# A change to a kernel

A Trainium2 kernel in raw Bass. Each change is traced through the code before it is run; then its result is given, and at the end why.

## The inputs

From the reference program:

~~~python
kernel_name = 'mk_decoder_postln_d2_seqx_r8_e0ef51'
~~~

The reference program's inputs, by name, type and shape:

~~~text
x: float32 [32, 128, 128]
ctx_768: float32 [32, 128, 96]
mask_BxS2_bf1: bool [32, 128]
mask_BxS_bk0: bool [32, 128]
L0_attn_w_rms_mix: float32 [128]
L0_attn_Wg: float32 [128, 128]
L0_attn_bg: float32 [128]
L0_attn_Wv: float32 [128, 128]
L0_attn_bv: float32 [128]
L0_attn_Wd: float32 [128, 128]
L0_attn_bd: float32 [128]
L0_attn_w_rms_attn: float32 [128]
L0_attn_Wqkv: float32 [384, 128]
L0_attn_Wo: float32 [128, 128]
L0_attn_w_rms_ffn: float32 [128]
L0_attn_Wgate: float32 [512, 128]
L0_attn_Wup: float32 [512, 128]
L0_attn_Wout: float32 [128, 512]
L0_xattn_Wq: float32 [128, 128]
L0_xattn_Wk: float32 [96, 128]
L0_xattn_Wv: float32 [96, 128]
L0_xattn_Wo: float32 [128, 128]
L0_ffn_w1: float32 [512, 128]
L0_ffn_b1: float32 [512]
L0_ffn_w2: float32 [128, 512]
L0_ffn_b2: float32 [128]
L1_attn_wq_conv: float32 [128, 1, 4]
L1_attn_bq_conv: float32 [128]
L1_attn_wk_conv: float32 [128, 1, 4]
L1_attn_bk_conv: float32 [128]
L1_attn_wv_conv: float32 [128, 1, 4]
L1_attn_bv_conv: float32 [128]
L1_attn_Wq: float32 [1024, 128]
L1_attn_bq: float32 [1024]
L1_attn_Wk: float32 [1024, 128]
L1_attn_bk: float32 [1024]
L1_attn_Wv: float32 [1024, 128]
L1_attn_bv: float32 [1024]
L1_attn_Wad: float32 [64, 128]
L1_attn_bad: float32 [64]
L1_attn_Wau: float32 [1024, 64]
L1_attn_bau: float32 [1024]
L1_attn_Wbeta: float32 [16, 128]
L1_attn_bbeta: float32 [16]
L1_attn_rms_w: float32 [16, 64]
L1_attn_Wgd: float32 [64, 128]
L1_attn_bgd: float32 [64]
L1_attn_Wgu: float32 [16, 64]
L1_attn_bgu: float32 [16]
L1_attn_Wo: float32 [128, 1024]
L1_attn_bo: float32 [128]
L1_xattn_Wq: float32 [128, 128]
L1_xattn_Wkv: float32 [256, 96]
L1_ffn_W_fc: float32 [512, 128]
L1_ffn_W_proj: float32 [128, 512]
~~~

## The kernel

This version passes the check below. Parts that the changes do not touch are left out, as marked.

~~~python
from contextlib import ExitStack
import numpy as np
import concourse.bass as bass
from concourse import mybir
F32 = mybir.dt.float32
BF16 = mybir.dt.bfloat16
U8 = mybir.dt.uint8
ALU = mybir.AluOpType
ACT = mybir.ActivationFunctionType
AX_X = mybir.AxisListType.X
P = 128
NB = 32
H = 16
DH = P // H
NU = 4
# ... lines 16 to 18 left out
FT = DFF // P
# ... lines 20 to 22 left out
LANES = 2
ROUNDS = NB // LANES
FIRST = 1
BIG = 2.0 ** 100
# ... lines 27 to 32 stand in the diff
        self.pe, self.act, self.dve, self.pool, self.loaded, self.stored = (
            [sem(f"{who}_{name}{s}") for s in range(LANES)]
            for who in ("pe_did", "act_did", "dve_did", "pool_did", "loaded", "stored"))
class Steps:
    def __init__(self, names):
        self.names = list(names)
        assert len(set(self.names)) == len(self.names), [n for n in names if self.names.count(n) > 1]
# ... lines 40 to 45 left out
    def upto(self, it, name):
        return it * len(self.names) + (FIRST + self.at[name])
    def before(self, it):
        return it * len(self.names) + FIRST
def attention_steps(a):
    units = range(NU)
# ... lines 52 to 65 left out
    for s, stage, back in slots:
# ... lines 67 to 69 left out
        before = eng.snap(it - 1)
        for s, stage, back in slots:
            advance(s, before if back else it, stage)
    for s, stage, back in slots:
# ... lines 74 to 76 left out
def decoder(nc, a):
    with ExitStack() as ctx:
# ... lines 79 to 85 left out
        ident = sb("ident", [P, P])
# ... lines 87 to 97 left out
        w_gate = sb("w_gate", [P, FT, P])
# ... lines 99 to 146 left out
        one = sb("one", [P, 1])
# ... lines 148 to 252 left out
            (b1, a["b1"]),
            (b2, a["b2"]),
# ... lines 255 to 266 stand in the diff
                if keymask:
                    pe.wait_ge(ph.dve[s], ph.DV.upto(it, "mask"))
                pe.wait_ge(ph.pool[s], ph.PO.upto(it, t + "Kbd"))
                for u in range(NU):
                    rows = slice(32 * u, 32 * u + 32)
                    last = mm(b[u][:, :], n.qT[rows, :], n.Kbd[rows, 0:HU, :], start=True, stop=not masked)
                    if not masked:
                        last.then_inc(ph.pe[s], ph.PE.step(s, f"{t}S{u}"))
                for u in range(NU):
                    if causal:
                        last = mm(b[u][:, :], ident_bf[:, :], causal_qk[:, :].unsqueeze(1).broadcast_to([P, HU, P]), start=False, stop=True)
                    if keymask:
                        last = mm(b[u][:, :], ones_bf[:, :], n.maskrow[:, :].unsqueeze(1).broadcast_to([P, HU, P]), start=False, stop=True)
                    if masked:
# ... lines 281 to 286 stand in the diff
                    last.then_inc(ph.pe[s], ph.PE.step(s, f"{t}T{u}"))
            if stage == t + "PV":
                for u in range(NU):
                    pe.wait_ge(ph.act[s], ph.AC.upto(it, f"{t}PT{u}"))
                    for j in range(HU):
                        last = mm(b[0][32 * j:32 * j + 32, u * P:(u + 1) * P], n.V[:, HU * u + j, :],
# ... lines 293 to 303 stand in the diff
            n, b = lane[s], lane[s].bank
            if stage == t + "qkv":
                act.wait_ge(ph.pe[s], ph.PE.upto(it, t + "qkv"))
                if t != "y":
                    act.activation(n.qT[:, :], b[0][:, 0:P], ACT.Copy).then_inc(ph.act[s], ph.AC.step(s, t + "q"))
                act.activation(n.V[:, :, 0:DH], b[2][:, 0:P].rearrange("p (h d) -> p h d", h=H), ACT.Copy)\
                    .then_inc(ph.act[s], ph.AC.step(s, t + "v"))
            for u in range(NU):
                if stage == f"{t}S{u}":
                    act.wait_ge(ph.dve[s], ph.DV.upto(it, f"{t}less{u}"))
# ... lines 314 to 317 left out
            if stage == t + "PV":
                act.wait_ge(ph.pe[s], ph.PE.upto(it, f"{t}PV{NU - 1}"))
                act.activation(n.OT[:, :], b[0][:, :], ACT.Copy).then_inc(ph.act[s], ph.AC.step(s, t + "O"))
            if stage == t + "AT" and t != "y":
                act.wait_ge(ph.pe[s], ph.PE.upto(it, t + "AT"))
                act.activation(n.AOT[:, :], b[2][:, 0:P], ACT.Copy).then_inc(ph.act[s], ph.AC.step(s, t + "AT"))
        def dve_attention(dve, ph, it, s, t, stage):
            n, b = lane[s], lane[s].bank
            if stage == t + "qkv":
                dve.wait_ge(ph.pe[s], ph.PE.upto(it, t + "qkv"))
                if t == "y":
                    dve.tensor_tensor(n.qT[:, :], b[0][:, 0:P], n.qmask[:, :], ALU.mult).then_inc(ph.dve[s], ph.DV.step(s, t + "q"))
                dve.tensor_copy(n.kT[:, :], b[1][:, 0:P]).then_inc(ph.dve[s], ph.DV.step(s, t + "k"))
            for u in range(NU):
                if stage == f"{t}S{u}":
                    dve.wait_ge(ph.pe[s], ph.PE.upto(it, f"{t}S{u}"))
# ... lines 334 to 336 left out
                    dve.tensor_tensor(n.zels[:, u, :].rearrange("p (h k) -> p h k", h=HU), scores,
                                      top.unsqueeze(2).broadcast_to([P, HU, P]), ALU.subtract).then_inc(ph.dve[s], ph.DV.step(s, f"{t}less{u}"))
            if stage == t + "norm":
                dve.wait_ge(ph.pe[s], ph.PE.upto(it, t + "OT"))
# ... lines 341 to 352 left out
        def ln_exp(act, ph, it, s, first, second, eps):
            n = lane[s]
            act.activation(n.lnv[:, :], n.bank[0][:, 0:P], ACT.Ln, bias=eps[:, 0:1]).then_inc(ph.act[s], ph.AC.step(s, first))
            act.wait_ge(ph.act[s], ph.AC.upto(it, first))
            act.activation(n.rstd[:, :], n.lnv[:, :], ACT.Exp, scale=-0.5).then_inc(ph.act[s], ph.AC.step(s, second))
        def sigmoid(act, ph, it, s, name, width):
            n = lane[s]
            act.activation(n.l[:, 0:width], n.e[:, 0:width], ACT.Ln, bias=one[:, 0:1]).then_inc(ph.act[s], ph.AC.step(s, name + "L"))
            act.wait_ge(ph.act[s], ph.AC.upto(it, name + "L"))
            act.activation(n.sg[:, 0:width], n.l[:, 0:width], ACT.Exp, scale=-1.0).then_inc(ph.act[s], ph.AC.step(s, name + "S"))
        s_pe, s_act, s_dve, s_pool = attention_steps("s")
        x_pe, x_act, x_dve, x_pool = attention_steps("x")
        ph = Part(sem, "a",
# ... lines 366 to 368 left out
            ["xn1", "zg", "zd", "zv", "th", "a", "xs", "scan", "x1", "xn2", *s_dve, "x2", "xn3", "zgate", "silu", "hidden",
                    "x3", "xr", "ln1", "mask", *x_dve, "xs2", "ln2", "top", "mx"],
# ... lines 371 to 377 left out
        pc = Part(sem, "c",
            ["h", "y", *norm_pe("a"), "mid", "gb", "al0", "al1", "Q0", "Q1", "cum0", "cum1", "K0", "K1", "ssq", "M", "KmT", "cdT", "cds", "V0", "V1",
             "T0", *SOLVE, "S", "Oi", "O0", "O1", "mo", "bc", "Wo1", *norm_pe("g"),
             *y_pe, *norm_pe("y"), "fc", "pj", *norm_pe("f")],
            ["hrelu", "yb", *norm_act("a"), "cE", "cL", "cS", "sE", "sL", "sS", "aE0", "aE1", "aL0", "aL1", "sqQ0", "Fp0", "Fm0", "Fp1", "Fm1", "sqQ1", "Qz1", "Qz0", "sqK0", "sqK1", "kL", "rk", "KmT", "cd", "cds",
             "T0", *[x for x in SOLVE if x != "A"],
             "sqO0", "sqO1", "oL", "oR", "fb", *norm_act("g"), *[x for x in y_act if x != "yq"], *norm_act("y"), "fr", *norm_act("f")],
# ... lines 385 to 391 stand in the diff
        w1_s, w2_s = lane[0].PT[:, 0, :].rearrange("p (t c) -> p t c", t=FT), lane[0].PT[:, 1, :].rearrange("p (t c) -> p t c", t=FT)
        w1_i, w2_i = lane[0].hq[:, :].rearrange("p (t c) -> p t c", t=FT), lane[1].hq[:, :].rearrange("p (t c) -> p t c", t=FT)
# ... lines 394 to 397 left out
        with nc.Block() as block:
            @block.sync
            def _(sp):
# ... lines 401 to 410 left out
            def _(pool):
# ... lines 412 to 421 left out
            def _(pe):
# ... lines 423 to 429 left out
            def _(dve):
                count = [0]
                def link(ins):
                    count[0] += 1
                    ins.then_inc(w_ready, 1)
                    dve.wait_ge(w_ready, count[0])
# ... lines 436 to 448 left out
                for w, ws, wi, s_w, n in ((w1_r, w1_s, w1_i, s_w1, FT), (w2_r, w2_s, w2_i, s_w2, 1)):
                    inv = lane[0].m[:, 0:n]
                    low = lane[0].m[:, 8:8 + n]
                    src = w if n == FT else w.rearrange("p t c -> p (t c)")
                    link(dve.tensor_reduce(s_w[:, :], src, AX_X, ALU.max))
                    link(dve.tensor_reduce(low, src, AX_X, ALU.min))
                    link(dve.scalar_tensor_tensor(s_w[:, :], low, -1.0, s_w[:, :], ALU.mult, ALU.max))
# ... lines 456 to 458 left out
                    link(dve.tensor_scalar(ws, ws, ROUND, -ROUND, ALU.add, ALU.add))
                    link(dve.tensor_scalar(wi, ws, -128.0, 127.0, ALU.max, ALU.min))
                assert count[0] == W_QUANTISED
                for k, w in ((0, w1_q), (1, w2_q)):
                    dve.wait_ge(w_turned, k + 1)
                    link(dve.tensor_copy(w[:, :, :].rearrange("p t c -> p (t c)"), lane[0].bank[k][:, 0:2 * P].bitcast(BF16)))
        PE, AC, DV, PO = ph.PE, ph.AC, ph.DV, ph.PO
        pe_did, act_did, dve_did, pool_did, loaded, stored = ph.pe, ph.act, ph.dve, ph.pool, ph.loaded, ph.stored
        STAGES = ("load", "rms1", "gdv", "gdvS", "rms2", *["s" + x for x in ATTENTION_STAGES], "sWo", "rms3", "ffn", "down", "ln1", "ln1v",
                  *["x" + x for x in ATTENTION_STAGES], "xWo", "ln2", "ln2v", "end")
        SLOTS = slots_of(STAGES, {
            "pe": (37, "010011110110101001001010101110010100001101011011010101001011001100011000110110001101",
                   "01"),
            "act": (38, "001101110101011010100000001100011001011110111100101010011101010000000011101010111001",
                   "11"),
            "dve": (35, "110101010111101101001010101001000010110101111001010101010011010110101100000001010101",
                   "01"),
            "pool": (41, "001101101010011110001101110010100000000010000010101110110100110110100101110111011001",
# ... lines 477 to 482 stand in the diff
                def load(s, q):
                    n = lane[s]
# ... lines 485 to 487 left out
                def store(s, it):
                    sp.wait_ge(dve_did[s], DV.upto(it, "ln2"))
# ... lines 490 to 504 left out
            def _(pool):
# ... lines 506 to 511 left out
            @block.tensor
            def _(pe):
                def advance(s, it, stage):
# ... lines 515 to 545 stand in the diff
                        last.then_inc(pe_did[s], PE.step(s, "gate"))
                        for j in range(FT):
# ... lines 548 to 578 stand in the diff
            @block.scalar
            def _(act):
                act.preload_act_table_set("natural_log_exp_and_others")
                def advance(s, it, stage):
                    n, b = lane[s], lane[s].bank
# ... lines 584 to 586 left out
                    elif stage == "rms1":
                        act.wait_ge(pe_did[s], PE.upto(it, "rms1"))
                        ln_exp(act, ph, it, s, "rms1l", "rms1", eps6)
                    elif stage == "gdv":
# ... lines 591 to 598 left out
                    elif stage == "rms2":
                        act.wait_ge(pe_did[s], PE.upto(it, "rms2"))
# ... lines 601 to 604 left out
                    elif stage == "rms3":
                        act.wait_ge(pe_did[s], PE.upto(it, "rms3"))
# ... lines 607 to 622 left out
            def _(dve):
                def advance(s, it, stage):
                    n, b = lane[s], lane[s].bank
                    def then(ins, name):
                        return ins.then_inc(dve_did[s], DV.step(s, name))
                    if stage == "rms1":
                        dve.wait_ge(loaded[s], 16 * IN_LOADS * (it + 1))
                        dve.wait_ge(act_did[s], AC.upto(it, "rms1"))
                        then(dve.scalar_tensor_tensor(n.xn[:, :], n.x0[:, :], w_rms[:, 0:1], n.rstd[:, :], ALU.mult, ALU.mult), "xn1")
                    elif stage == "gdv":
                        dve.wait_ge(pe_did[s], PE.upto(it, "gdv"))
# ... lines 634 to 646 left out
                    elif stage == "rms2":
                        dve.wait_ge(act_did[s], AC.upto(it, "rms2"))
                        then(dve.scalar_tensor_tensor(n.xn[:, :], n.x1[:, :], w_rms[:, 1:2], n.rstd[:, :], ALU.mult, ALU.mult), "xn2")
                    elif stage == "sWo":
                        dve.wait_ge(pe_did[s], PE.upto(it, "sWo"))
                        dve.wait_ge(stored[s], 16 * it + FIRST)
                        then(dve.tensor_tensor(n.x2[:, :], b[2][:, P:2 * P], n.x1[:, :], ALU.add), "x2")
                    elif stage == "rms3":
                        dve.wait_ge(act_did[s], AC.upto(it, "rms3"))
                        then(dve.scalar_tensor_tensor(n.xn[:, :], n.x2[:, :], w_rms[:, 2:3], n.rstd[:, :], ALU.mult, ALU.mult), "xn3")
                    elif stage == "ffn":
                        dve.wait_ge(pe_did[s], PE.upto(it, "gate"))
# ... lines 659 to 664 left out
                    elif stage == "down":
                        dve.wait_ge(pe_did[s], PE.upto(it, "down"))
# ... lines 667 to 671 left out
                        then(dve.tensor_tensor(n.x1[:, :], b[1][:, 0:P], n.rstd[:, :], ALU.mult), "ln1")
                        then(dve.tensor_scalar(n.maskrow[0:1, :], n.mask_u8[0:1, :], 1.0, BIG, ALU.subtract, ALU.mult), "mask")
                    elif stage == "xWo":
                        dve.wait_ge(pe_did[s], PE.upto(it, "xWo"))
                        then(dve.tensor_tensor(n.x3[:, :], b[2][:, P:2 * P], n.x1[:, :], ALU.add), "xs2")
                    elif stage == "ln2v":
                        dve.wait_ge(act_did[s], AC.upto(it, "ln2r"))
                        then(dve.tensor_tensor(n.x2[:, :], b[1][:, 0:P], n.rstd[:, :], ALU.mult), "ln2")
                        dve.wait_ge(dve_did[s], DV.upto(it, "ln2"))
# ... lines 681 to 686 left out
        GROUP = 4
# ... lines 688 to 692 left out
        with nc.Block() as block:
            @block.sync
            def _(sp):
                with sp.Fori(0, GROUNDS) as it:
                    for s, n in enumerate(lane):
                        first = sp.snap((it * LANES + s) * GROUP)
# ... lines 699 to 702 left out
                    for s, n in enumerate(lane):
                        first = sp.snap((it * LANES + s) * GROUP)
                        sp.wait_ge(qh.dve[s], qh.DV.upto(it, "xq"))
                        sp.sem_inc(waits_passed, 1)
                        sp.dma_start(xints[bass.ds(first, GROUP)].rearrange("b p c -> p b c"), n.xq[:, :, :]).then_inc(qh.stored[s], 16)
# ... lines 708 to 710 left out
            def _(pool):
# ... lines 712 to 714 left out
            def _(pe):
# ... lines 716 to 722 left out
            def _(dve):
                count = [0]
                def link(ins):
                    count[0] += 1
                    ins.then_inc(in_scale, 1)
                    dve.wait_ge(in_scale, count[0])
# ... lines 729 to 754 left out
        with nc.Block() as block:
            @block.gpsimd
            def _(pool):
# ... lines 758 to 760 left out
            def _(dve):
                count = [0]
                def link(ins):
                    count[0] += 1
                    ins.then_inc(hid_scale, 1)
                    dve.wait_ge(hid_scale, count[0])
# ... lines 767 to 769 left out
                link(dve.tensor_tensor(top, top, bias_1[:, :], ALU.add))
# ... lines 771 to 780 left out
                link(dve.tensor_scalar(bias_2[:, :], bias_2[:, :], ROUND, -ROUND, ALU.add, ALU.add))
                link(dve.tensor_tensor(bias_2[:, :], bias_2[:, :], s_2[:, :], ALU.mult))
        CSTAGES = ("h", "y", "lna", "lnav", "conv", "silu", "gate", "alpha", "Q", "F", "qk", "ssq", "M", "cd", "cds", "V", "T0", *SOLVE, "S", "O", "norm1", "bc", "Wo1", "lng", "lngv",
                   *["y" + x for x in ATTENTION_STAGES], "lny", "lnyv", "fc", "pj", "lnf", "lnfv")
        CSLOTS = slots_of(CSTAGES, {
            "pe": (42, "011100100101111100101001110010101010010011010010010011011010010101110101010111001100",
                   "0110100010010001010101111001"),
            "act": (39, "110110110001111101101100001110010101010100101001010010001110010110100111010110110100",
                   "1101100100010010001010110001"),
            "dve": (45, "010001011100111001001101001101100011001001000111101000101010110101010111010100101100",
                   "1100100000101010101110011111"),
            "pool": (49, "001110101011101001010001000100011010001011011100001101111100011011011010100010101001",
# ... lines 793 to 798 stand in the diff
                for p in (j, j + NP // 2):
                    for lo, hi in halves:
# ... lines 801 to 805 left out
        def with_identity(pool, it, s, k):
            n = lane[s]
            pool.tensor_tensor(n.TI[:, k % 2, :, :], (n.PT0, n.PT1)[k % 2][:, :, 1, :], unit[:, :].unsqueeze(1).broadcast_to([P, NP, DK]), ALU.add)\
# ... lines 809 to 814 stand in the diff
            else:
                pe.wait_ge(pc.act[s], pc.AC.upto(it, f"ln{t}sq"))
                mm(b[0][:, 0:P], mean[:, :], n.sq[:, :], start=True, stop=True).then_inc(pc.pe[s], pc.PE.step(s, f"ln{t}v"))
        def act_norm(act, it, s, t, stage):
            n, b = lane[s], lane[s].bank
# ... lines 820 to 825 left out
        with nc.Block() as block:
            @block.sync
            def _(sp):
# ... lines 829 to 834 left out
                def store(s, it):
                    sp.wait_ge(pc.dve[s], pc.DV.upto(it, "lnf"))
# ... lines 837 to 840 left out
                with sp.Fori(0, ROUNDS - 1) as it:
                    for s in range(LANES):
                        sp.wait_ge(pc.dve[s], pc.DV.upto(it, "lx"))
# ... lines 844 to 851 left out
            def _(pool):
                def advance(s, it, stage):
                    n = lane[s]
                    if stage == "T0":
                        pool.wait_ge(pc.act[s], pc.AC.upto(it, "T0"))
# ... lines 857 to 868 left out
            def _(pe):
                def advance(s, it, stage):
                    n, b = lane[s], lane[s].bank
                    def act_did(name):
                        pe.wait_ge(pc.act[s], pc.AC.upto(it, name))
                    def dve_did(name):
                        pe.wait_ge(pc.dve[s], pc.DV.upto(it, name))
                    def pair_out(p, first=0):
                        return b[first + p // 4][:, (p % 4) * P:(p % 4 + 1) * P]
                    def channels(w, k, src, first, name):
                        for i in range(2):
                            rows = slice(QR * (k + i), QR * (k + i + 1))
                            mm(b[first + i][:, :], bias3[rows, 4 * P:5 * P], of_pair[rows, :, :], start=True, stop=False, skip_group_check=True)
                        for i in range(2):
                            for p in range(4 * i, 4 * i + 4):
                                last = mm(pair_out(p, first), w[:, p, :], src, start=False, stop=True, skip_group_check=True)
                            last.then_inc(pc.pe[s], pc.PE.step(s, f"{name}{i}"))
# ... lines 886 to 896 stand in the diff
                        last.then_inc(pc.pe[s], pc.PE.step(s, "y"))
                    if stage == "lna":
                        pe_norm(pe, it, s, "a", "lna")
# ... lines 900 to 908 stand in the diff
                    if stage == "alpha":
                        for i in range(2):
# ... lines 911 to 930 left out
                    def solve_out(p, at, bank, col=0, width=DK):
                        first = (p % 4) * width + col
# ... lines 933 to 953 left out
                    if stage == "cd":
                        dve_did("dd")
                        xp(b[3][:, 2 * P:3 * P], n.ccdd[:, 0, :], ident[:, :])
                        xp(b[3][:, 3 * P:4 * P], n.ccdd[:, 1, :], ident[:, :]).then_inc(pc.pe[s], pc.PE.step(s, "cdT"))
                    if stage == "cds":
                        act_did("cd")
                        for hh, (lo, hi) in enumerate(halves):
                            mm(b[2][lo:hi, 2 * P:2 * P + 2 * NP], ident[:, 0:DK], n.cd[:, :, :, 2 * hh:2 * hh + 2], start=True, stop=True)
                            last = mm(b[2][lo:hi, 2 * P + 2 * NP:2 * P + 3 * NP], ident[:, DK:P], n.cd[:, 0, :, 2 * hh:2 * hh + 2], start=True, stop=True)
                        last.then_inc(pc.pe[s], pc.PE.step(s, "cds"))
                    if stage == "V":
                        act_did("KmT")
                        cv = n.h[:, 2 * P:3 * P]
                        for c in range(2):
                            for hh, (lo, hi) in enumerate(halves):
                                mm(b[c][lo:hi, :], cv[:, c * DK:(c + 1) * DK], w_v1[:, NP * hh:NP * (hh + 1), :], start=True, stop=False)
                            for hh, (lo, hi) in enumerate(halves):
                                rows = slice(QR * (2 + hh), QR * (3 + hh))
# ... lines 972 to 977 stand in the diff
                            for lo, hi in halves:
                                last = mm(solve_out(p, slice(lo, hi), 2), n.PT0[lo:hi, p, 0, :], ident[lo:hi, lo:hi], start=True, stop=True)
                        last.then_inc(pc.pe[s], pc.PE.step(s, "T0"))
                    for k in range(LEVELS):
                        PT, W = (n.PT0, n.PT1)[k % 2], n.W if k > 0 else n.cV[:, 0, :, :]
                        if stage == f"X{k}":
                            if k == 0:
                                act_did("T0")
# ... lines 986 to 1026 left out
                    if stage == "S":
# ... lines 1028 to 1032 left out
                        last.then_inc(pc.pe[s], pc.PE.step(s, "S"))
                    if stage == "O":
                        dve_did("AT1")
                        held()
                        for c in range(2):
                            for p, src, dst in tiles():
                                last = mm(solve_out(p, dst, 0, c * DK, P), n.cV[src, c, p, :], n.AT[src, p // 4, c, p % 4, :],
# ... lines 1040 to 1042 left out
                        dve_did("S")
                        held()
                        for p in range(NP):
                            for lo, hi in halves:
                                last = mm(solve_out(p, slice(lo, hi), 0, DK, P), n.S[lo:hi, p, :], n.Qz[lo:hi, p, :], start=False, stop=True,
                                          skip_group_check=True)
# ... lines 1049 to 1054 stand in the diff
                                p = 2 * j + odd
# ... lines 1056 to 1067 stand in the diff
                        last.then_inc(pc.pe[s], pc.PE.step(s, "Wo1"))
                    if stage == "lng":
                        pe_norm(pe, it, s, "g", "lng")
                    if stage == "lngv":
# ... lines 1072 to 1092 stand in the diff
                        last.then_inc(pc.pe[s], pc.PE.step(s, "pj"))
                    if stage == "lnf":
                        pe_norm(pe, it, s, "f", "lnf")
                    if stage == "lnfv":
                        pe_norm(pe, it, s, "f", "lnfv")
                in_rounds(pe, advance, CSLOTS["pe"])
            @block.scalar
            def _(act):
                def advance(s, it, stage):
                    n, b = lane[s], lane[s].bank
                    def pe_did(name):
                        act.wait_ge(pc.pe[s], pc.PE.upto(it, name))
                    def dve_did(name):
                        act.wait_ge(pc.dve[s], pc.DV.upto(it, name))
                    def act_did(name):
                        act.wait_ge(pc.act[s], pc.AC.upto(it, name))
# ... lines 1109 to 1182 left out
                    elif stage[0] == "X":
                        k = int(stage[1:])
                        pe_did(stage)
                        new, out = (n.PT1, n.PT0)[k % 2][:, 0:4, :, :], b[2][:, :].rearrange("p (a k t) -> p a k t", a=4, k=2)
                        if k == LEVELS - 2:
                            new, out = new[:, :, 1, :], out[:, :, 1, :]
# ... lines 1189 to 1212 left out
            def _(dve):
                def advance(s, it, stage):
                    n, b = lane[s], lane[s].bank
                    def then(ins, name):
                        return ins.then_inc(pc.dve[s], pc.DV.step(s, name))
                    def pe_did(name):
                        dve.wait_ge(pc.pe[s], pc.PE.upto(it, name))
                    def act_did(name):
                        dve.wait_ge(pc.act[s], pc.AC.upto(it, name))
                    def dve_did(name):
                        dve.wait_ge(pc.dve[s], pc.DV.upto(it, name))
# ... lines 1224 to 1300 left out
                    elif stage[0] == "X":
                        k = int(stage[1:])
                        pe_did(stage)
                        new, out = (n.PT1, n.PT0)[k % 2][:, 4:8, :, :], b[3][:, :].rearrange("p (a k t) -> p a k t", a=4, k=2)
                        if k == LEVELS - 2:
                            new, out = new[:, :, 1, :], out[:, :, 1, :]
# ... lines 1307 to 1314 left out
                        then(dve.tensor_tensor(by_bank(n.S), solved(2), by_bank(n.Fp[:, :, DK - 1:DK].broadcast_to([P, NP, DK])), ALU.mult), "S")
                    elif stage == "norm1":
                        pe_did("mo")
                        then(dve.scalar_tensor_tensor(n.zs[:, 0:P], n.t2[:, 0:P], 1e-6, b[2][:, 0:P], ALU.mult, ALU.add), "ve")
                        act_did("oR")
                        then(dve.tensor_tensor(n.f[:, :], n.rk[:, :], n.gb[:, 0:P], ALU.mult), "f")
                    elif stage == "bc":
                        act_did("fb")
# ... lines 1323 to 1325 left out
                    elif stage == "Wo1":
                        pe_did("Wo1")
                        then(dve.scalar_tensor_tensor(n.x3[:, :], b[2][:, 0:P], b_o1[:, 0:1], x, ALU.add, ALU.add), "xs")
                    elif stage == "yAT":
                        pe_did("yAT")
                        then(dve.tensor_tensor(n.x3[:, :], b[2][:, 0:P], n.x1[:, :], ALU.add), "ys")
                    elif stage == "fc":
                        act_did("fr")
# ... lines 1334 to 1357 stand in the diff
                        dve_attention(dve, pc, it, s, "y", stage)
                in_rounds(dve, advance, CSLOTS["dve"])
def layout(v):
# ... lines 1361 to 1364 left out
    def stack(*ws):
        return np.stack(ws, axis=1)
    bf16 = mybir.dt.np(BF16)
    r = np.arange(P)
    future = r[:, None] < r[None, :]
    heads = np.array([2 * p + (half if p < NP // 2 else 1 - half) for half in range(2) for p in range(NP)])
    rows_of = np.array([QR * (q % NP // 2) + 2 * (q // NP) + q % 2 for q in range(H)])
    hsel = np.zeros((P, NP, QR), np.float32)
# ... lines 1373 to 1457 left out
~~~

## The check

Each version is built for the chip and then run in the instruction-level simulator with its race detector on. The run must end, and the outputs must be finite and agree with the reference within bounds. A version can fail by a data race, a semaphore race, a deadlock, NaN or inf, wrong values, a read of memory that it has not written, or a refusal by the build. The simulator fills memory that was never written with NaN and refuses most reads of bytes that still belong to an earlier tile. The race detector takes semaphore waits and drains, with what follows from them, as order. Queue order serves between TensorE's matmuls and transposes, except in the row-tile case below; on another engine it does not order a compute instruction's write after an earlier compute instruction's read, whatever the distance. It also counts as data races, when nothing orders them, two engines on one PSUM bank and 32-partition quadrant, reads included; two matmuls from different row tiles of one tiling mode into one bank and quadrant; and two Pool instructions in which different Q7 cores both read or both write the same 16 partitions, the cores being counted from each operand's start partition. A wait on an engine's compute instruction covers its earlier compute instructions. Most reads of SBUF or PSUM bytes last written under another tensor's name are refused, padding included.

## Change 1, to the kernel above

~~~diff
--- before.py
+++ after.py
@@ -27,6 +27,29 @@
 LOW = -40.0
 ROUND = 1.5 * 2.0 ** 23
 ATT_SCALE = float(DH) ** -0.5
+def spike_thresholds(steps=5, beta=0.9, level=1.0):
+    one = np.float32(1.0)
+    def spikes(y):
+        mem, count = np.float32(0.0), 0
+        for _ in range(steps):
+            reset = one if mem - np.float32(level) > 0 else np.float32(0.0)
+            mem = np.float32(beta) * mem + y - reset * np.float32(level)
+            count += int(mem - np.float32(level) > 0)
+        return count
+    def value(bits):
+        return np.array([bits], np.int32).view(np.float32)[0]
+    found = []
+    for k in range(steps):
+        low, high = 0, int(np.array([4.0], np.float32).view(np.int32)[0])
+        while high - low > 1:
+            middle = (low + high) // 2
+            if spikes(value(middle)) > k:
+                high = middle
+            else:
+                low = middle
+        found.append(float(value(low)))
+    return found
+SPIKE_AT = spike_thresholds()
 class Part:
     def __init__(self, sem, name, pe, act, dve, pool):
         self.PE, self.AC, self.DV, self.PO = Steps(pe), Steps(act), Steps(dve), Steps(pool)
@@ -255,12 +278,17 @@
         ]
         mm = nc.tensor.matmul
         xp = nc.tensor.transpose
-        def pe_attention(pe, ph, it, s, t, project, causal, keymask, stage):
+        def keep_warm(bank, units):
+            for first in range(0, units, FT):
+                cols = min(FT, units - first) * P
+                mm(bank[:, 0:cols], ident[:, :], w_gate[:, :, :].rearrange("p a b -> p (a b)")[:, 0:cols], start=True, stop=True)
+        def pe_attention(pe, ph, it, s, t, project, causal, keymask, stage, warm):
             n, b = lane[s], lane[s].bank
             masked = causal or keymask
             if stage == t + "qkv":
                 project()
             if stage == f"{t}S0":
+                keep_warm(b[3], warm["S"])
                 pe.wait_ge(ph.act[s], ph.AC.upto(it, t + "v"))
                 if t == "y":
                     pe.wait_ge(ph.dve[s], ph.DV.upto(it, t + "q"))
@@ -281,6 +309,9 @@
                         last.then_inc(ph.pe[s], ph.PE.step(s, f"{t}S{u}"))
             for u in range(NU):
                 if stage == f"{t}P{u}":
+                    if warm["P"]:
+                        pe.wait_ge(ph.dve[s], ph.DV.upto(it, f"{t}less{u}"))
+                        keep_warm(b[u], warm["P"])
                     pe.wait_ge(ph.act[s], ph.AC.upto(it, f"{t}P{u}"))
                     for j in range(HU):
                         last = xp(b[u][:, j * P:(j + 1) * P], n.zels[:, u, j * P:(j + 1) * P], ident[:, :])
@@ -293,11 +324,13 @@
                                   n.PT[:, u, j * P:(j + 1) * P], start=True, stop=True)
                     last.then_inc(ph.pe[s], ph.PE.step(s, f"{t}PV{u}"))
             if stage == t + "OT":
+                keep_warm(b[1], warm["OT"])
                 pe.wait_ge(ph.act[s], ph.AC.upto(it, t + "O"))
                 for u in range(NU):
                     last = xp(b[1][:, u * P:(u + 1) * P], n.OT[:, u * P:(u + 1) * P], ident[:, :])
                 last.then_inc(ph.pe[s], ph.PE.step(s, t + "OT"))
             if stage == t + "AT":
+                keep_warm(b[2], warm["AT"])
                 pe.wait_ge(ph.dve[s], ph.DV.upto(it, t + "out"))
                 xp(b[2][:, 0:P], n.AO[:, :], ident[:, :]).then_inc(ph.pe[s], ph.PE.step(s, t + "AT"))
         def act_attention(act, ph, it, s, t, stage):
@@ -385,7 +418,7 @@
             ["hq1", "hq2", "x3", "lna", *[f"cv{j}{c}" for j in range(4) for c in range(3)], "zc", "zm", "c4", "zgb", "aM0", "aM1",
              "Qd0", "Qd1", "Km0", "Kp0", "Km1", "Kp1", "t2", "Mm", "cc", "dd", "P0", "cV0", "cV1", *[f"X{k}" for k in range(LEVELS - 1)],
              "AT0", "AT1", "S", "ve", "f", "ON", "xs", "lng", "qmask", "yq", *y_dve, "ys", "lny", "fr2",
-             "ly", "ls1", *[x for i in range(2, 6) for x in (f"lt{i}", f"lm{i}", f"ls{i}")], "lx", "lnf"],
+             *[f"ls{i}" for i in range(1, 6)], "lx", "lnf"],
             [*[f"TI{k}" for k in range(LEVELS - 1)], *y_pool])
         w_raw = lane[0].Kbd[:, 0:2 * FT, :]
         w1_r, w2_r = w_raw[:, 0:FT, :], w_raw[:, FT:2 * FT, :]
@@ -477,6 +510,8 @@
                    "11"),
         })
         IN_LOADS = 3
+        WARM = {"rms1": 1, "gdv": 1, "rms2": 1, "sqkv": 1, "sWo": 1, "rms3": 1, "ffn": 1, "down": 1, "ln1": 1, "ln1v": 1, "xqkv": 1, "xWo": 1, "ln2": 1, "ln2v": 1,
+                "s": {"S": 1, "P": 1, "OT": 1, "AT": 1}, "x": {"S": 1, "P": 1, "OT": 1, "AT": 1}}
         with nc.Block() as block:
             @block.sync
             def _(sp):
@@ -515,31 +550,38 @@
                     n, b = lane[s], lane[s].bank
                     if stage == "rms1":
                         pe.wait_ge(dve_did[s], DV.before(it))
+                        keep_warm(b[0], WARM["rms1"])
                         pe.wait_ge(act_did[s], AC.upto(it, "sq1"))
                         mm(b[0][:, 0:P], mean[:, :], n.sq[:, :], start=True, stop=True).then_inc(pe_did[s], PE.step(s, "rms1"))
                     if stage == "gdv":
+                        keep_warm(b[1], WARM["gdv"])
                         pe.wait_ge(dve_did[s], DV.upto(it, "xn1"))
                         for j in range(3):
                             last = mm(b[1][:, j * P:(j + 1) * P], w_gdv[:, j, :], n.xn[:, :], start=True, stop=True)
                         last.then_inc(pe_did[s], PE.step(s, "gdv"))
                     if stage == "rms2":
+                        keep_warm(b[0], WARM["rms2"])
                         pe.wait_ge(act_did[s], AC.upto(it, "sq2"))
                         mm(b[0][:, 0:P], mean[:, :], n.sq[:, :], start=True, stop=True).then_inc(pe_did[s], PE.step(s, "rms2"))
                     if stage[0] == "s" and stage[1:] in ATTENTION_STAGES:
                         def self_project():
+                            keep_warm(b[1], WARM["sqkv"])
                             pe.wait_ge(dve_did[s], DV.upto(it, "xn2"))
                             mm(b[0][:, 0:P], w_qkv[:, 0, :], n.xn[:, :], start=True, stop=True)
                             mm(b[1][:, 0:P], w_qkv[:, 1, :], n.xn[:, :], start=True, stop=True)
                             mm(b[2][:, 0:P], n.xn[:, :], w_qkv[:, 2, :], start=True, stop=True)\
                                 .then_inc(pe_did[s], PE.step(s, "sqkv"))
-                        pe_attention(pe, ph, it, s, "s", self_project, True, False, stage)
+                        pe_attention(pe, ph, it, s, "s", self_project, True, False, stage, WARM["s"])
                     if stage == "sWo":
+                        keep_warm(b[3], WARM["sWo"])
                         pe.wait_ge(act_did[s], AC.upto(it, "sAT"))
                         mm(b[2][:, P:2 * P], w_o[:, :], n.AOT[:, :], start=True, stop=True).then_inc(pe_did[s], PE.step(s, "sWo"))
                     if stage == "rms3":
+                        keep_warm(b[0], WARM["rms3"])
                         pe.wait_ge(act_did[s], AC.upto(it, "sq3"))
                         mm(b[0][:, 0:P], mean[:, :], n.sq[:, :], start=True, stop=True).then_inc(pe_did[s], PE.step(s, "rms3"))
                     if stage == "ffn":
+                        keep_warm(b[1], WARM["ffn"])
                         pe.wait_ge(dve_did[s], DV.upto(it, "xn3"))
                         for j in range(FT):
                             last = mm(b[1][:, j * P:(j + 1) * P], w_gate[:, j, :], n.xn[:, :], start=True, stop=True)
@@ -548,31 +590,38 @@
                             last = mm(b[3][:, j * P:(j + 1) * P], w_up[:, j, :], n.xn[:, :], start=True, stop=True)
                         last.then_inc(pe_did[s], PE.step(s, "up"))
                     if stage == "down":
+                        keep_warm(b[0], WARM["down"])
                         pe.wait_ge(dve_did[s], DV.upto(it, "hidden"))
                         for j in range(FT):
                             last = mm(b[0][:, 0:P], w_out[:, j, :], n.h[:, j * P:(j + 1) * P], start=(j == 0), stop=(j == FT - 1))
                         last.then_inc(pe_did[s], PE.step(s, "down"))
                     if stage == "ln1":
+                        keep_warm(b[1], WARM["ln1"])
                         pe.wait_ge(dve_did[s], DV.upto(it, "xr"))
                         mm(b[1][:, 0:P], center[:, :], n.x3[:, :], start=True, stop=True).then_inc(pe_did[s], PE.step(s, "ln1c"))
                     if stage == "ln1v":
+                        keep_warm(b[0], WARM["ln1v"])
                         pe.wait_ge(act_did[s], AC.upto(it, "ln1sq"))
                         mm(b[0][:, 0:P], mean[:, :], n.sq[:, :], start=True, stop=True).then_inc(pe_did[s], PE.step(s, "ln1v"))
                     if stage[0] == "x" and stage[1:] in ATTENTION_STAGES:
                         def cross_project():
+                            keep_warm(b[2], WARM["xqkv"])
                             pe.wait_ge(dve_did[s], DV.upto(it, "ln1"))
                             mm(b[0][:, 0:P], w_xqo[:, 0, :], n.x1[:, :], start=True, stop=True)
                             mm(b[1][:, 0:P], w_xkv[0:CTX, 0, :], n.ctxT[0:CTX, :], start=True, stop=True)
                             mm(b[2][:, 0:P], n.ctxT[0:CTX, :], w_xkv[0:CTX, 1, :], start=True, stop=True)\
                                 .then_inc(pe_did[s], PE.step(s, "xqkv"))
-                        pe_attention(pe, ph, it, s, "x", cross_project, False, True, stage)
+                        pe_attention(pe, ph, it, s, "x", cross_project, False, True, stage, WARM["x"])
                     if stage == "xWo":
+                        keep_warm(b[3], WARM["xWo"])
                         pe.wait_ge(act_did[s], AC.upto(it, "xAT"))
                         mm(b[2][:, P:2 * P], w_xqo[:, 1, :], n.AOT[:, :], start=True, stop=True).then_inc(pe_did[s], PE.step(s, "xWo"))
                     if stage == "ln2":
+                        keep_warm(b[1], WARM["ln2"])
                         pe.wait_ge(dve_did[s], DV.upto(it, "xs2"))
                         mm(b[1][:, 0:P], center[:, :], n.x3[:, :], start=True, stop=True).then_inc(pe_did[s], PE.step(s, "ln2c"))
                     if stage == "ln2v":
+                        keep_warm(b[0], WARM["ln2v"])
                         pe.wait_ge(act_did[s], AC.upto(it, "ln2sq"))
                         mm(b[0][:, 0:P], mean[:, :], n.sq[:, :], start=True, stop=True).then_inc(pe_did[s], PE.step(s, "ln2v"))
                 in_rounds(pe, advance, SLOTS["pe"])
@@ -793,6 +842,8 @@
                    "0001011101111100011010101010"),
         })
         C_LOADS = 4
+        CWARM = {"h": 1, "w2": 1, "conv": 1, "gate": 1, "T0": 1, "norm1": 1, "bc": 1, "fc": 1, "pj": 1, "yqkv": 1, "Wo1": 1, "lna": 1, "lnav": 1, "lng": 1, "lngv": 1, "lny": 1, "lnyv": 1, "lnf": 1, "lnfv": 1,
+                 "y": {"S": 1, "P": 1, "OT": 1, "AT": 1}}
         halves = ((0, DK), (DK, P))
         def tiles():
             for j in range(NP // 2):
@@ -809,6 +860,7 @@
                 .then_inc(pc.pool[s], pc.PO.step(s, f"TI{k}"))
         def pe_norm(pe, it, s, t, stage):
             n, b = lane[s], lane[s].bank
+            keep_warm(b[3 if stage == "lng" else 0 if stage[-1] == "v" else 2], CWARM[stage])
             if stage == "ln" + t:
                 pe.wait_ge(pc.dve[s], pc.DV.upto(it, {"a": "x3", "g": "xs", "y": "ys", "f": "lx"}[t]))
                 mm(b[1][:, 0:P], center[:, :], n.x3[:, :], start=True, stop=True).then_inc(pc.pe[s], pc.PE.step(s, f"ln{t}c"))
@@ -886,11 +938,13 @@
                     x, inner = n.xpad[:, 3:3 + P], n.h[:, 3 * P:4 * P]
                     if stage == "h":
                         pe.wait_ge(pc.dve[s], pc.DV.before(it))
+                        keep_warm(b[0], CWARM["h"])
                         pe.wait_ge(pc.loaded[s], 16 * C_LOADS * (it + 1))
                         for j in range(FT):
                             last = mm(b[0][:, j * P:(j + 1) * P], w1_q[:, j, :], n.xq[:, 0, :], start=True, stop=True)
                         last.then_inc(pc.pe[s], pc.PE.step(s, "h"))
                     if stage == "y":
+                        keep_warm(b[1], CWARM["w2"])
                         dve_did("hq2")
                         for j in range(FT):
                             last = mm(b[1][:, 0:P], w2_q[:, j, :], n.hq[:, j * P:(j + 1) * P], start=(j == 0), stop=(j == FT - 1))
@@ -900,9 +954,11 @@
                     if stage == "lnav":
                         pe_norm(pe, it, s, "a", "lnav")
                     if stage == "conv":
+                        keep_warm(b[2], CWARM["conv"])
                         dve_did("lna")
                         mm(b[0][:, 0:P], w_mid[:, :], x, start=True, stop=True).then_inc(pc.pe[s], pc.PE.step(s, "mid"))
                     if stage == "gate":
+                        keep_warm(b[1], CWARM["gate"])
                         dve_did("c4")
                         mm(b[1][:, 0:P], w_gu[:, :], inner, start=True, stop=True)
                         mm(b[1][:, P:2 * P], w_beta[:, :], x, start=True, stop=True).then_inc(pc.pe[s], pc.PE.step(s, "gb"))
@@ -972,6 +1028,7 @@
                                 last = mm(b[c][lo:hi, :], ones_bf[rows, 0:DK], bias3[rows, 0:4 * P], start=False, stop=True)
                             last.then_inc(pc.pe[s], pc.PE.step(s, f"V{c}"))
                     if stage == "T0":
+                        keep_warm(b[3], CWARM["T0"])
                         dve_did("P0")
                         held()
                         for p in range(NP):
@@ -1049,6 +1106,7 @@
                             if p % 4 == 3:
                                 last.then_inc(pc.pe[s], pc.PE.step(s, f"O{p // 4}"))
                     if stage == "norm1":
+                        keep_warm(b[2], CWARM["norm1"])
                         act_did("sqO1")
                         for odd in range(2):
                             for j in range(4):
@@ -1056,12 +1114,16 @@
                                 last = mm(b[2][QR * j:QR * (j + 1), 0:P], hmean[:, p, :], n.B[:, p, :], start=(odd == 0), stop=(odd == 1))
                         last.then_inc(pc.pe[s], pc.PE.step(s, "mo"))
                     if stage == "bc":
+                        keep_warm(b[3], CWARM["bc"])
                         dve_did("f")
                         for p in (0, 4, 1, 5, 2, 6, 3, 7):
                             rows = slice(DK * (p // 4), DK * (p // 4) + DK)
                             last = mm(pair_out(p, 2), expand[rows, p, :], n.f[rows, :], start=True, stop=True)
                         last.then_inc(pc.pe[s], pc.PE.step(s, "bc"))
                     if stage == "Wo1":
+                        if CWARM["Wo1"]:
+                            act_did("fb")
+                            keep_warm(b[2], CWARM["Wo1"])
                         dve_did("ON")
                         for p in range(NP):
                             last = mm(b[2][:, 0:P], w_o1[:, p, :], n.D[:, p, :], start=(p == 0), stop=(p == NP - 1))
@@ -1072,21 +1134,24 @@
                         pe_norm(pe, it, s, "g", "lngv")
                     if stage[0] == "y" and stage[1:] in ATTENTION_STAGES:
                         def project():
+                            keep_warm(b[3], CWARM["yqkv"])
                             dve_did("lng")
                             mm(b[0][:, 0:P], w_yq[:, :], n.x1[:, :], start=True, stop=True)
                             mm(b[1][:, 0:P], w_ykv[0:CTX, 0, :], n.ctxT[0:CTX, :], start=True, stop=True)
                             mm(b[2][:, 0:P], n.ctxT[0:CTX, :], w_ykv[0:CTX, 1, :], start=True, stop=True).then_inc(pc.pe[s], pc.PE.step(s, "yqkv"))
-                        pe_attention(pe, pc, it, s, "y", project, False, False, stage)
+                        pe_attention(pe, pc, it, s, "y", project, False, False, stage, CWARM["y"])
                     if stage == "lny":
                         pe_norm(pe, it, s, "y", "lny")
                     if stage == "lnyv":
                         pe_norm(pe, it, s, "y", "lnyv")
                     if stage == "fc":
+                        keep_warm(b[2], CWARM["fc"])
                         dve_did("lny")
                         for j in range(FT):
                             last = mm(b[1][:, j * P:(j + 1) * P], w_fc[:, j, :], n.x2[:, :], start=True, stop=True)
                         last.then_inc(pc.pe[s], pc.PE.step(s, "fc"))
                     if stage == "pj":
+                        keep_warm(b[2], CWARM["pj"])
                         dve_did("fr2")
                         for j in range(FT):
                             last = mm(b[0][:, 0:P], w_proj[:, j, :], n.h[:, j * P:(j + 1) * P], start=(j == 0), stop=(j == FT - 1))
@@ -1334,24 +1399,11 @@
                         then(dve.tensor_tensor(n.h[:, :], n.h[:, :], n.h[:, :], ALU.mult), "fr2")
                     elif stage == "pj":
                         pe_did("pj")
-                        y, t = n.AO[:, :], n.qT[:, :]
-                        less = [n.AOT[:, :], n.OT[:, 0:P]]
-                        total = n.OT[:, P:2 * P]
-                        then(dve.tensor_copy(y, b[0][:, 0:P]), "ly")
-                        dve_did("ly")
-                        then(dve.tensor_scalar(total, y, 1.0, None, ALU.is_gt), "ls1")
-                        for i in range(2, 6):
-                            was, new = less[i % 2], less[(i + 1) % 2]
-                            if i == 2:
-                                then(dve.scalar_tensor_tensor(t, y, 0.9, y, ALU.mult, ALU.add), "lt2")
-                                dve_did("lt2")
-                                then(dve.scalar_tensor_tensor(new, y, 1.0, t, ALU.is_gt, ALU.subtract), "lm2")
-                            else:
-                                then(dve.scalar_tensor_tensor(t, was, -0.9, y, ALU.mult, ALU.add), f"lt{i}")
-                                dve_did(f"lt{i}")
-                                then(dve.scalar_tensor_tensor(new, was, -1.0, t, ALU.is_lt, ALU.subtract), f"lm{i}")
-                            dve_did(f"lm{i}")
-                            then(dve.scalar_tensor_tensor(total, new, -1.0, total, ALU.is_lt, ALU.add), f"ls{i}")
+                        y, total = b[0][:, 0:P], n.OT[:, P:2 * P]
+                        then(dve.tensor_scalar(total, y, SPIKE_AT[0], None, ALU.is_gt), "ls1")
+                        for i in range(1, 5):
+                            dve_did(f"ls{i}")
+                            then(dve.scalar_tensor_tensor(total, y, SPIKE_AT[i], total, ALU.is_gt, ALU.add), f"ls{i + 1}")
                         dve_did("ls5")
                         then(dve.scalar_tensor_tensor(n.x3[:, :], total, 0.2, n.x2[:, :], ALU.mult, ALU.add), "lx")
                     if stage[0] == "y" and stage != "y":
~~~

### Trace

1. Hunks in order.
   - `spike_thresholds` and `SPIKE_AT`: five host-side constants.
   - `keep_warm(bank, units)`: fp32 matmuls of `ident` and `w_gate` into `bank[:, 0:cols]`. `pe_attention` gains `warm`, with calls on b[3] (S0), b[u] (P), b[1] (OT) and b[2] (AT).
   - `Part "c"`: the DVE names `ly`, `lt*`, `lm*` go; `ls1`..`ls5` stay.
   - `WARM`, all 1. Part a calls: b[0] in rms1, rms2, rms3, down, ln1v, ln2v; b[1] in gdv, sqkv, ffn, ln1, ln2; b[2] in xqkv; b[3] in sWo, xWo.
   - `CWARM`, all 1. `pe_norm` picks b[3] for lng, b[0] for names ending in v, else b[2]. Other calls: h b[0], w2 b[1], conv b[2], gate b[1], T0 b[3], norm1 b[2], bc b[3], Wo1 b[2], yqkv b[3], fc b[2], pj b[2].
   - DVE `pj`: the scratch chain is replaced by five compares that read b[0].

2. The operation itself. With units = 1, `cols = min(FT, 1) * P` = 128, so one matmul writes 128 fp32 columns from column 0, which fits a bank of 512. Both operands come from `sb(...)` with no dtype argument, and `ident` already serves the transposes. `start=True, stop=True` opens and closes its group. The Trainium skill (PSUM page) says a first matmul clears the bits of the whole bank on the written quadrants. The bank must therefore hold no open sum. `w_gate` was already read in ffn with no weight-load wait inside that block, so its load is settled before it. Legality closes.

3. Part a, start of a round. rms1 runs `pe.wait_ge(dve_did[s], DV.before(it))` before warming b[0]. That covers the DVE "ln2" of the previous round, which waits for "ln2r", the act step after the b[0] read. It also covers the b[1] read that gdv's warm would meet. The value is FIRST = 1 for round 0, and it·len + 1 in a middle round and in the last. rms2 warms b[0] after the gdv stage waited for "xn1", which itself waits for act "rms1". These close.

4. sqkv warms b[1], which held the gdv outputs. PE has waited for act "sq2". The lines that tie "sq2" to "x1" are left out. The DVE list puts "x1" after zg, zd and zv, and rms2 squares x1, so the printed names point to an order. No fault is visible.

5. Attention in part a. S0 warms b[3]. For s, its last readers are those of the previous round's PT3, waited for in xPV. For x, they are the readers of "up", waited for through "hidden". S3 then uses a 32-row tile after a full-array matmul, which is a different tiling mode, and the masked code already mixes both modes in one bank. P{u} first waits for `less{u}`, the DVE step whose source is the scores, and then warms b[u]. OT warms b[1] and AT warms b[2], and PV has waited for all four act PT steps. These close.

6. Rest of part a. sWo warms b[3] while act may read sAT from b[2]: different banks. rms3 b[0] follows the wait for "sO". ffn b[1] follows the wait for "sout". down b[0] follows "xn3". ln1 b[1] follows "hidden". ln1v b[0] follows "xr", later than "x3". xqkv b[2] follows "sq3" and "xn3", later than "x2". xWo, ln2 and ln2v mirror these cases. No pending reader appears.

7. Part c, front. h warms b[0] after `DV.before(it)`; w2 warms b[1] under the same wait. lna warms b[2], idle since the previous round. lnav warms b[0], whose "hrelu" read precedes the awaited "hq2". conv b[2] is idle; gate b[1] follows "lna". T0 warms b[3] before "P0"; "dd" and act "cd" have been waited for. Whether P0 itself reads b[3] is in lines left out, so that question stays undecided.

8. Part c, middle. norm1 warms b[2] after O waited for DVE "S". bc warms b[3] while DVE "ve" reads b[2]. Wo1 waits for act "fb" and warms b[2], but whether "ON" also reads b[2] is in lines left out. lng picks b[3]. That matters because `b[2][:, 0:P]` holds the Wo1 result that DVE "xs" reads, and `pe_norm` warms before it waits for "xs". lngv b[0] follows "sqO1" and "ON". yqkv b[3] follows "ON".

9. Is lny in the same position as lng? The preceding PE stage is yAT: `xp(b[2][:, 0:P], n.AO[:, :], ident[:, :]).then_inc(..."yAT")`. Its consumer on DVE is `pe_did("yAT")` and then `dve.tensor_tensor(n.x3[:, :], b[2][:, 0:P], n.x1[:, :], ALU.add)`, named "ys". For stage "lny" the bank expression goes: not "lng"; last letter "y", not "v"; hence 2. The call `keep_warm(b[2], 1)` stands above `pe.wait_ge(pc.dve[s], ... "ys")`.

10. Trip for lane 0, it = 0. PE waits for "yout", issues the transpose into b[2][:, 0:128], and raises yAT. The next PE stage of that lane is lny, whose first instruction writes b[2][:, 0:128] with a `w_gate` block. No wait on this lane's DVE lies between. No slot of lane 1 intervenes either: lane 0's yAT and lny stand next to each other in `CSLOTS["pe"]`. A middle trip and the last repeat this with larger semaphore values only. DVE "ys" needs yAT's count, so it reads after the transpose, yet nothing orders the warm write after that read. The Trainium skill (PSUM page) names TensorE writing a bank and quadrant that VectorE reads as a collision. Here the bytes are the same too, so `x3` could also take weight values.

11. Remaining places. lnyv warms b[0] after "ys", and "yO" was waited for earlier. fc b[2] comes after "ys"; pj b[2] is idle. lnf warms b[2] while DVE reads b[0] in ls1..ls5: different banks. lnfv warms b[0] after "lx". h in the next round follows "lnf".

12. The compares. Each `ls` step reads fp32 b[0] and SBUF `total`, so only one input is PSUM. Each waits for the step before, and "lx" waits for "ls5". The names `ls1`..`ls5` match `range(1, 6)`. The thresholds come from bisecting the spike count of the fp32 recurrence, which closes if the count rises with y. The removed scratch buffers take their waits with them.

13. Weighing. Part a shows no fault, and T0 and Wo1 rest on unseen lines. The lny warm write against the DVE "ys" read of b[2] has no order on any schedule and is met in the first round of part c. Wrong values are possible behind it, but the unordered pair is what the detector meets first. The forecast is a data race on lane bank 2.

Verdict before the run: it fails with a data race (chance of passing: 4 in 100).

### Result

The version failed with a data race.

~~~text
PsumBankConflict: PSUM bank conflict (core 0): DVE READ(bank0) and the earlier PE WRITE(bank0) both use PSUM bank 2, partitions 0-31, and nothing orders them: the earlier instruction is PE instruction #5835 and engine DVE is only synchronized with PE instructions through #5834.
Prior Instruction I-3880 :  PE Matmult out=[dt.float32@bank0_set+1024:[[2048, 128], [1, 128]]] in=[dt.float32@w_gate_set:[[512, 128], [1, 128]], dt.float32@ident_set:[[128, 128], [1, 128]]] start_tensor_calc=True stop_tensor_calc=True tile_size=(128, 128) tile_position=(0, 0) 
Current Instruction I-6480 : DVE TensorTensor wait:S[pe_did_c0]>=59 out=[dt.float32@x3_0_set:[[128, 128], [1, 128]]] in=[dt.float32@bank0_set+1024:[[2048, 128], [1, 128]], dt.float32@x1_0_set:[[128, 128], [1, 128]]] op=AluOpType.add  update:S[dve_did_c0]++1
~~~

## Trying a fix

Steps 9 and 10 found it: PE #5835, I-3880, is the `lny` warm matmul from `w_gate_set` into lane 0's bank 2; DVE I-6480 is "ys", synchronized only through #5834, the `yAT` transpose. Bank 3 suits: `yPV` already waited for its last reader.

~~~diff
--- before.py
+++ after.py
@@ -861,5 +861,5 @@
         def pe_norm(pe, it, s, t, stage):
             n, b = lane[s], lane[s].bank
-            keep_warm(b[3 if stage == "lng" else 0 if stage[-1] == "v" else 2], CWARM[stage])
+            keep_warm(b[3 if stage in ("lng", "lny") else 0 if stage[-1] == "v" else 2], CWARM[stage])
             if stage == "ln" + t:
                 pe.wait_ge(pc.dve[s], pc.DV.upto(it, {"a": "x3", "g": "xs", "y": "ys", "f": "lx"}[t]))
~~~

At `lny`, PE now warms b[3], while "ys" reads b[2]; `yPV` has waited for `yPT3`, the last act step on b[3]. The later b[2] warm in `fc` follows the wait for "ys". No semaphore count or buffer changes. T0 and Wo1 come before this point in lane 0's round and raised no message. What remains is a later hidden fault, or wrong values if the spike count does not rise steadily with y. Chance of passing: 90 in 100.

The patched version passed the check.

The check finds no unordered pair for the `lny` warm matmul in bank 3 and no other fault; the version was not run on a chip. The patch cures the fault and keeps every warm matmul, with no added wait. That `yPT3` is the last act step on b[3] rests on left-out lines. Warming b[2] after the wait for "ys" would also do, but gives up the filler during that wait.

## Why change 1 failed

The deciding rule is the check's: two engines on one PSUM bank and quadrant need an order between them, and "ys" waiting for "yAT" orders only the read after the transpose. The Trainium skill (PSUM page) gives the chip's rule.

Before the change, PE's first instruction in `lny` was its wait for "ys", so its later writes to bank 2 came after the read.

A chip could give wrong results too. The same page says that accesses which collide in time raise an error and mostly give wrong reads. A warm write that lands first replaces the transposed attention output with weights.

The trace in hindsight. The forecast was right. Steps 9 and 10 decided it: they evaluated the bank expression for "lny" and placed the warm write above the wait for "ys".

The message confirms step 2's fp32 operands and its width of 128 columns. Steps 4, 7 and 8 left doubts on unprinted lines (`x1`, `P0`, `ON`). The patched version keeps the warm matmuls of `sqkv`, `T0` and `Wo1` and passes, so the check finds no unordered pair there. Step 12 is inexact for `ls1`, which does not read `total` and waits for "pj"; only `ls2` to `ls5` read `total` and wait for the step before. It also left open whether the count rises with y; the outputs of the patched version agree with the reference within bounds.

To carry over. When filler matmuls are placed ahead of a stage's own wait, take each call's bank, evaluating any selector expression per stage name. Check that an earlier PE wait, directly or through what follows from it, orders the warm write after the last access to that bank by another engine.
